# A change to a kernel

A Trainium2 kernel in raw Bass. Each change is traced through the code before it is run; then its result is given, and at the end why.

## The inputs

From the reference program:

~~~python
kernel_name = 'mk_macaron_d1_jaxref_r8_ac37a9'
_drawn_inputs = setup_inputs
def setup_inputs(seed: int=0):
    np.random.seed(seed)
    _w = jnp.asarray
    def _L0_attn_setup():
        import jax, jax.numpy as jnp
        import numpy as np
        D_MODEL = 128
        NUM_HEADS = 16
        D_K = D_MODEL // NUM_HEADS
        BATCH, SEQ = (2, 256)
        key = jax.random.key(seed)
        k = jax.random.split(key, 5)
        std = np.sqrt(2.0 / (D_MODEL + D_MODEL)).astype(np.float32)
        return {'x': jax.random.normal(k[0], (BATCH, SEQ, D_MODEL), dtype=jnp.float32), 'WQ': jax.random.normal(k[1], (D_MODEL, D_MODEL), dtype=jnp.float32) * std, 'WK': jax.random.normal(k[2], (D_MODEL, D_MODEL), dtype=jnp.float32) * std, 'WV': jax.random.normal(k[3], (D_MODEL, D_MODEL), dtype=jnp.float32) * std, 'WO': jax.random.normal(k[4], (D_MODEL, D_MODEL), dtype=jnp.float32) * std}
    _L0_attn_in = _L0_attn_setup()
    def _L0_ffn_setup():
        import jax, jax.numpy as jnp
        import numpy as np
        B, T, D, H, E, TOPK = (2, 256, 128, 256, 8, 2)
        key = jax.random.key(seed)
        ks = jax.random.split(key, 5)
        s_in = 1.0 / np.sqrt(D)
        s_hid = 1.0 / np.sqrt(H)
        return {'x': jax.random.normal(ks[0], (B, T, D), dtype=jnp.float32), 'gate_w': jax.random.normal(ks[1], (E, D), dtype=jnp.float32) * s_in, 'w1': jax.random.normal(ks[2], (E, H, D), dtype=jnp.float32) * s_in, 'w2': jax.random.normal(ks[3], (E, D, H), dtype=jnp.float32) * s_hid, 'w3': jax.random.normal(ks[4], (E, H, D), dtype=jnp.float32) * s_in}
    _L0_ffn_in = _L0_ffn_setup()
    _d = {'L0_attn_x': _L0_attn_in['x'], 'L0_attn_WQ': _L0_attn_in['WQ'], 'L0_attn_WK': _L0_attn_in['WK'], 'L0_attn_WV': _L0_attn_in['WV'], 'L0_attn_WO': _L0_attn_in['WO'], 'L0_ffn_gate_w': _L0_ffn_in['gate_w'], 'L0_ffn_w1': _L0_ffn_in['w1'], 'L0_ffn_w2': _L0_ffn_in['w2'], 'L0_ffn_w3': _L0_ffn_in['w3']}
    _x0 = _d['L0_attn_x']
    _d['L0_attn_x'] = jax.random.normal(jax.random.fold_in(jax.random.key(seed), 1), (16, 256, 128), dtype=_x0.dtype)
    del _x0
    return _d
def setup_inputs(seed=0):
    import zlib
    import numpy as np
    out = dict(_drawn_inputs(seed))
    spreads = {}
    factors = {}
    for name, (base, spread) in spreads.items():
        noise = np.random.default_rng([zlib.crc32(name.encode()), seed]).standard_normal(out[name].shape)
        drawn = base * np.exp(spread * noise) if base else spread * noise
        out[name] = jnp.asarray(drawn.astype(out[name].dtype))
    for name, factor in factors.items():
        out[name] = (out[name] * factor).astype(out[name].dtype)
    return out
~~~

## The kernel

This version passes the check below. Parts that the changes do not touch are left out, as marked.

~~~python
from contextlib import ExitStack
import numpy as np
import concourse.bass as bass
from concourse import mybir
F32 = mybir.dt.float32
F16 = mybir.dt.float16
BF16 = mybir.dt.bfloat16
I32 = mybir.dt.int32
ALU = mybir.AluOpType
ACT = mybir.ActivationFunctionType
AX = mybir.AxisListType
P = 128
D = 128
SEQ = 256
HEADS, DK = 16, 8
E, HID = 8, 256
TILES = 4
GTOK = TILES * P
CHUNKS = E * HID // P
LAG = 3
HG = 4
PAIRS = 8
HALF = 64
WSCALE = 256.0
EPS = 1e-5
NEG = -1.0e30
# ... lines 27 to 33 stand in the diff
RT = (24, 20)
# ... lines 35 to 59 stand in the diff
D_O = 1
def freed(n):
    return n + 1
def done(n, depth=0):
    return n + 1 + depth
def build_macaron(nc, x_in, w_up1, w_up3, w_down, w_small, out, batches):
    groups = batches * SEQ // GTOK
    assert groups == GROUPS and batches == 2 * GROUPS
    rows = [n * SLOTS for n in NT]
    sorted_x = [nc.dram_tensor(f"sorted_x{k}", (rows[k], 2 * D), F16, kind="Internal").ap() for k in range(2)]
    qk_rows = [nc.dram_tensor(f"qk_rows{k}", (P, 4, GTOK), F16, kind="Internal").ap() for k in range(2)]
    sorted_y = [nc.dram_tensor(f"sorted_y{k}", (rows[k], D), F32, kind="Internal").ap() for k in range(2)]
    ctx = ExitStack()
    with ctx:
        def sb(name, shape, dt):
            return ctx.enter_context(nc.sbuf_tensor(name, shape, dt))
        def sem(name):
            return ctx.enter_context(nc.semaphore(name))
        X = sb("X", [P, groups * TILES * D], F32)
        w1h = sb("w1h", [P, E * HID], F16)
        w1l = sb("w1l", [P, E * HID], F16)
        w3h = sb("w3h", [P, E * HID], F16)
        w3l = sb("w3l", [P, E * HID], F16)
        w2h = sb("w2h", [P, CHUNKS * D], F16)
        w2l = sb("w2l", [P, CHUNKS * D], F16)
        NSMALL = 4 * D + E
# ... lines 86 to 88 left out
        ident = sb("ident", [P, P], F32)
        ident_h = sb("ident_h", [P, P], F16)
        ident_b = sb("ident_b", [P, P], BF16)
        causal = sb("causal", [P, 4, P], BF16)
        causal_t = sb("causal_t", [P, 4, P], BF16)
        rank = sb("rank", [P, ALL, E], F32)
# ... lines 95 to 103 stand in the diff
        minus_half = sb("minus_half", [P, TILES], F32)
        rstd = sb("rstd", [P, TILES], F32)
        xn = sb("xn", [P, TILES, D], F32)
        xh = sb("xh", [P, 2, GTOK], F16)
        xl = sb("xl", [P, 2, GTOK], F16)
        r_stats = sb("r_stats", [P, 4, TILES, 6], F32)
# ... lines 110 to 112 left out
        r_xn = sb("r_xn", [P, TILES, D], F32)
        warm = sb("warm", [P, 2], F32)
        xs = sb("xs", [P, ALL, 2 * D], F16)
        xth = sb("xth", [P, 2, 2, GTOK], F16)
        logit = sb("logit", [P, ALL, E], F32)
        masked = sb("masked", [P, ALL, E], F32)
        score = sb("score", [P, ALL, E], F32)
        hot1 = sb("hot1", [P, ALL, E], F32)
        hot2 = sb("hot2", [P, ALL, E], F32)
# ... lines 122 to 134 stand in the diff
        weight = sb("weight", [P, 2, 2, ALL], F32)
        yg = sb("yg", [P, D_YG, 2, D], F32)
        qksplit = sb("qksplit", [P, 2, 4, GTOK], F16)
        zc = sb("zc", [P, 2, 2, PAIRS, GTOK], F16)
        yb = sb("yb", [P, D_IO, 2, D], F32)
        vaug = sb("vaug", [P, 2, TILES, HEADS, 32], F32)
# ... lines 141 to 147 left out
        on = sb("on", [P, 2, D], F32)
# ... lines 149 to 153 left out
        def part_of(n, shape, dt=F16):
            size = n * int(np.prod(shape)) // (1 if dt is F32 else 2)
            cols = pt_flat[:, taken[0]:taken[0] + size]
            taken[0] += size
            assert taken[0] <= D_PT * 3 * 512
            if dt is not F32:
                cols = cols.bitcast(dt)
            if len(shape) == 1:
                return cols.rearrange("p (n a) -> p n a", n=n)
            return cols.rearrange("p (n a b) -> p n a b", n=n, a=shape[0])
        silu = part_of(D_H, [2 * SLOTS], F32)
        prod = part_of(D_H, [2 * SLOTS], F32)
        hidh = part_of(D_HID, [2 * SLOTS])
        hidl = part_of(D_HID, [2 * SLOTS])
        xd = part_of(2, [2, SLOTS])
        xt = part_of(D_XT, [2, SLOTS])
        bank = ctx.enter_context(nc.psum_tensor("bank", [P, 8, 512], F32))
        B_H1, B_H3, B_T = 0, 2, 5
        B_Y = 4, 7
        B_S, B_ST, B_O = 0, 2, 5
        B_M0, B_M1 = 6, 7
        t_bank = bank[:, B_T, 0:SLOTS].bitcast(F16)
        def y_half(n):
            return bank[:, B_Y[n % 2], 0:2 * D]
        def rt_bank(g):
            return bank[:, B_H1 + g % 2, :].bitcast(F16)
        def rg_bank(g):
            return bank[:, B_H3 + g % 2, 0:TILES * E]
        x_loaded = [sem(f"x_loaded{g}") for g in range(GROUPS)]
        small_loaded = sem("small_loaded")
        w_loaded = [sem(f"w_loaded{k}") for k in range(12)]
        w_hi = sem("w_hi")
        w_lo = sem("w_lo")
# ... lines 187 to 206 left out
        hi_done = sem("hi_done")
        lo_done = sem("lo_done")
# ... lines 209 to 224 left out
        tiles_done = sem("tiles_done")
# ... lines 226 to 228 left out
        y_stored = [sem(f"y_stored{k}") for k in range(D_IO)]
# ... lines 230 to 240 left out
        m1_ready = sem("m1_ready")
        m1_freed = sem("m1_freed")
# ... lines 243 to 260 left out
        def unit_count(s, k):
            return s * (RT[0] // D_YG)
# ... lines 263 to 267 left out
        GATED = RT[1] // TILES
        assert batches == FIRST + 6
# ... lines 270 to 275 left out
            if isinstance(g, int) and (g < 2 or g == 2 and which < 3):
                return M0_ATT + 4 * g + which
            if isinstance(g, int) and g == groups - 1 and which == 3:
                return M0_ATT + 42
            return M0_ATT + 6 * g - 6 + which + (2 if which == 3 else 0)
# ... lines 281 to 286 stand in the diff
        def block_par(p, m):
            return (T_DENSE[p] + m) % 2
        def block_end(k):
            p = max(p for p in range(3) if T_DENSE[p] <= k)
            return U_DENSE[p] + E * (k - T_DENSE[p]) + E - 1
        def tile_unit(k):
            s = 1 if k >= Y_TILE[1] else 0
            return U_TILE[s] + k - Y_TILE[s]
# ... lines 295 to 317 left out
        def _(sp):
            xv = x_in.rearrange("(t p) d -> p t d", p=P)
            Xv = X[:, :].rearrange("p (t d) -> p t d", d=D)
# ... lines 321 to 325 left out
            def fill(k):
                sp.dma_start(sorted_x[k].rearrange("(t p) d -> p t d", p=P),
                             zeros[:, :].unsqueeze(1).broadcast_to([P, rows[k] // P, 2 * D])).then_inc(zeroed[k], 16)
# ... lines 329 to 334 left out
            def load(s, i):
                x, uses = x_place(s, i)
                k = Y_TILE[s] + i
                if k >= D_XT:
                    sp.wait_ge(h3_ready, done(tile_unit(k - D_XT)))
                sp.dma_start_transpose(xt[:, x], sorted_x[s][i * SLOTS:(i + 1) * SLOTS, :])\
                    .then_inc(xt_loaded[x], 16)
            def store(s, i):
                y, _ = y_place(s, i)
                sp.wait_ge(y_copied, done(Y_TILE[s] + i, D_Y))
                sp.dma_start(sorted_y[s][i * SLOTS:(i + 1) * SLOTS, :].rearrange("(u p) d -> p u d", p=P), yb[:, y])\
                    .then_inc(y_stored[y], 16)
# ... lines 347 to 352 left out
            def stack(g, par, half):
# ... lines 354 to 357 left out
                pairs = slice(4 * half, 4 * half + 4)
                for r, parts in enumerate((slice(1, 3), slice(1, 4, 2), slice(0, 3, 2))):
# ... lines 360 to 379 left out
            def experts(s):
                sp.wait_ge(scattered[s], 16 * 2 * RT[s])
                for i in range(D_XT):
                    load(s, i)
                for i in range(NT[s]):
                    if i + D_XT < NT[s]:
                        load(s, i + D_XT)
                    if i >= LAG:
                        store(s, i - LAG)
                    if s == 0 and i == NT[0] - LAG - 1:
                        keep_products(0, 0)
                    if s == 0 and i == NT[0] - LAG:
# ... lines 392 to 394 left out
                for i in range(NT[s] - LAG, NT[s]):
# ... lines 396 to 413 left out
            def routed_finished(g):
                sp.wait_ge(x_sum, 2 * (RT[0] + TILES * (g + 1)))
# ... lines 416 to 427 left out
            sp.wait_ge(out_done, 16 * (RT[1] // TILES + BLOCKS[1] + BLOCKS[2]))
        @block.gpsimd
        def _(pool):
            ps = nc.gpsimd
            ps.memset(zeros[:, :], 0.0).then_inc(consts, 1)
            ps.memset(minus_half[:, :], -0.5).then_inc(consts, 1)
            ps.memset(ident[:, :], 0.0).then_inc(consts, 1)
            pool.wait_ge(consts, 3)
            ps.affine_select(out=ident[:, :], in_=ident[:, :], compare_op=ALU.not_equal, fill=1.0, base=0,
                             pattern=[[-1, P]], channel_multiplier=1).then_inc(consts, 1)
            pool.wait_ge(consts, 4)
            ps.tensor_copy(ident_h[:, :], ident[:, :]).then_inc(consts, 1)
            ps.tensor_copy(ident_b[:, :], ident[:, :]).then_inc(consts, 1)
            def routing_constants():
                ps.iota(rank[:, :, :], pattern=[[0, ALL], [-1, E]], base=E, channel_multiplier=0,
                        allow_small_or_imprecise_dtypes=True).then_inc(consts, 1)
                ps.memset(ones_b[:, :], 1.0).then_inc(consts, 1)
# ... lines 445 to 453 stand in the diff
                pool.wait_ge(consts, 15)
                ps.affine_select(out=earlier[:, :], in_=earlier[:, :], compare_op=ALU.is_ge, fill=0.0,
                                 base=-1, pattern=[[1, P]], channel_multiplier=-1).then_inc(consts, 1)
                ps.affine_select(out=before[:, :, :], in_=before[:, :, :], compare_op=ALU.is_ge, fill=0.0,
                                 base=-1, pattern=[[1, E], [-1, E]], channel_multiplier=0).then_inc(consts, 1)
                ps.affine_select(out=causal[:, :, :], in_=causal[:, :, :], compare_op=ALU.is_ge, fill=NEG,
                                 base=0, pattern=[[0, 4], [-1, P]], channel_multiplier=1).then_inc(consts, 1)
                ps.affine_select(out=causal_t[:, :, :], in_=causal_t[:, :, :], compare_op=ALU.is_ge, fill=NEG,
                                 base=0, pattern=[[0, 4], [1, P]], channel_multiplier=-1).then_inc(consts, 1)
            def attention_constants():
                pool.wait_ge(w_lo, 13)
                for par in range(2):
                    ps.memset(zc[:, par, 0].rearrange("p a b -> p (a b)").bitcast(F32), 0.0)\
                        .then_inc(consts, 1)
                    ps.memset(zc[:, par, 1], 1.0).then_inc(consts, 1)
                ps.memset(vaug[:, :], 0.0).then_inc(vaug_set, 1)
                pool.wait_ge(vaug_set, 1)
                ps.memset(vaug[:, :, :, :, DK:DK + 1], 1.0).then_inc(vaug_set, 1)
            def layer_norm(n):
                hold(pool, ln_mean, TILES * (n + 1))
                ps.tensor_scalar(var_eps[:, :], meanvar[:, :, 1], EPS, None, ALU.add).then_inc(eps_added, 1)
                pool.wait_ge(eps_added, done(n))
                ps.tensor_tensor(rstd[:, :], var_eps[:, :], minus_half[:, :], ALU.pow).then_inc(rstd_done, 1)
            def route_norm(s, g, buf):
                n = GROUPS * s + g
                hold(pool, r_mean, TILES * (n + 1))
                ps.tensor_scalar(r_var_eps[:, buf, :], r_meanvar[:, buf, :, 1], EPS, None, ALU.add)\
                    .then_inc(r_eps_added, 1)
# ... lines 482 to 493 stand in the diff
                    pool.wait_ge(xs_lo, GROUPS * s + (R0[s] + RT[s]) // TILES)
                    pool.wait_ge(zeroed[s], 16)
                for k in ks:
                    if pace is not None:
                        pace(2 * t + k)
                    ps.indirect_dma_start(
                        out=sorted_x[s],
                        out_offset=bass.IndirectOffsetOnAxis(ap=row[:, s, k, t:t + 1], axis=0),
                        in_=xs[:, R0[s] + t, :], in_offset=None).then_inc(scattered[s], 16)
# ... lines 503 to 509 stand in the diff
                for k in ks:
                    ps.indirect_dma_start(
                        out=yg[:, t % D_YG, k, :], out_offset=None, in_=sorted_y[s],
                        in_offset=bass.IndirectOffsetOnAxis(ap=row[:, s, k, t:t + 1], axis=0))\
                        .then_inc(gathered[t % D_YG], 16)
# ... lines 515 to 517 left out
            for t in range(RT[0]):
# ... lines 519 to 522 left out
            def clamp(b, q):
                hold(pool, m_combined, done(b))
                ps.tensor_scalar(negmax_h[:, q % 2],
# ... lines 526 to 555 left out
            while sent < 2 * RT[1]:
                pool.wait_ge(hi_done, done(U_DENSE[1] + unit, D_H))
# ... lines 558 to 560 left out
            for t in range(RT[1]):
# ... lines 562 to 564 left out
        def _(act):
            s_ = nc.scalar
            act.sem_inc(silu_done, D_H)
            act.sem_inc(hi_done, D_H)
            act.sem_inc(y_copied, D_Y)
            for q in range(D_IO):
                act.sem_inc(y_stored[q], 16)
# ... lines 572 to 578 left out
            def rows_high(s, g):
                act.wait_ge(r_xn_done, TILES * (GROUPS * s + g + 1))
                s_.activation(xs[:, bass.ds(TILES * g, TILES), 0:D], r_xn[:, :, :], ACT.Copy)\
# ... lines 582 to 603 left out
            def hidden(n):
                act.wait_ge(h1_ready, done(n))
                act.wait_ge(prod_done, freed(n))
                s_.activation(silu[:, n % D_H], bank[:, B_H1 + n % 2, :], ACT.Silu, scale=1.0 / WSCALE)\
                    .then_inc(silu_done, 1)
            def hidden_high(n):
                act.wait_ge(prod_done, done(n, D_H))
                act.wait_ge(y_ready, freed(n))
                s_.activation(hidh[:, n % D_HID], prod[:, n % D_H], ACT.Copy).then_inc(hi_done, 1)
            def y_copy(s, i):
                y, uses = y_place(s, i)
                n = U_TILE[s] + i
                act.wait_ge(y_ready, done(n, D_HID))
                act.wait_ge(y_stored[y], 16 + 16 * uses)
                s_.activation(yb[:, y].rearrange("p a b -> p (a b)"), y_half(n), ACT.Copy)\
                    .then_inc(y_copied, 1)
            def first_units(n):
                for i in range(LAG):
                    hidden(n + i)
                    hidden_high(n + i)
            def experts(s, beside=None, dense_next=False):
                for i in range(NT[s]):
                    n = U_TILE[s] + i + LAG
                    y_copy(s, i)
                    if i + LAG < NT[s] or dense_next:
                        hidden(n)
                        if i + LAG == NT[s] - 1 and dense_next:
                            block_copy(2, 0)
                        hidden_high(n)
                    if beside:
                        beside(i + LAG)
            def dense(p, beside=None):
                for m in range(BLOCKS[p]):
                    final = m == BLOCKS[p] - 1
                    for e in range(E):
                        n = U_DENSE[p] + E * m + e + LAG
                        if not final or e + LAG < E or p < 2:
# ... lines 641 to 688 left out
            def step(b, q, G, prev=True, route=None):
                for u in range(PAIRS):
# ... lines 691 to 705 left out
                    if b == ROUTED and u == 3:
                        tanh(1, 0, RT[1])
# ... lines 708 to 724 left out
            def first_groups(slot):
                first = NT[0] - 6
# ... lines 727 to 756 left out
            for i in range(LAG):
                hidden(U_DENSE[1] + i)
                if i == 0:
                    o_high(M1_TAIL + 2)
                hidden_high(U_DENSE[1] + i)
# ... lines 762 to 765 left out
        def _(dve):
            v_ = nc.vector
            dve.sem_inc(prod_done, D_H)
            dve.sem_inc(lo_done, D_H)
# ... lines 770 to 774 left out
            def x_tile(t, n=1):
                return X[:, bass.ds(t * D, n * D)]
# ... lines 777 to 808 left out
            def rows_low(s, g):
                dve.wait_ge(xs_hi, GROUPS * s + g + 1)
                sl = bass.ds(TILES * g, TILES)
                v_.tensor_tensor(xs[:, sl, D:2 * D], r_xn[:, :, :], xs[:, sl, 0:D],
# ... lines 813 to 817 left out
            def logits(g):
                dve.wait_ge(m0_ready, done(m0_route(g) + 1))
                v_.tensor_copy(logit[:, bass.ds(TILES * g, TILES), :],
# ... lines 821 to 825 left out
            def bc(col, n):
                return col.unsqueeze(2).broadcast_to([P, n, E])
            links = [0]
            def link(ins):
                ins.then_inc(gate_step, 1)
                links[0] += 1
                dve.wait_ge(gate_step, links[0])
            def first(src, peak, which, hot, t0, n):
                ts = slice(t0, t0 + n)
                link(v_.tensor_reduce(top[:, peak, ts], src[:, ts, :], AX.X, ALU.max))
                link(v_.tensor_tensor(score[:, ts, :], src[:, ts, :], bc(top[:, peak, ts], n), ALU.is_equal))
                link(v_.tensor_tensor(score[:, ts, :], score[:, ts, :], rank[:, ts, :], ALU.mult))
                link(v_.tensor_reduce(top[:, which, ts], score[:, ts, :], AX.X, ALU.max))
                link(v_.tensor_tensor(hot[:, ts, :], score[:, ts, :], bc(top[:, which, ts], n), ALU.is_equal))
            def highest(t0, n):
                first(logit, 0, 1, hot1, t0, n)
            def second(t0, n, s=None):
                ts = slice(t0, t0 + n)
                link(v_.scalar_tensor_tensor(masked[:, ts, :], hot1[:, ts, :], NEG, logit[:, ts, :],
                                             ALU.mult, ALU.add))
                first(masked, 2, 3, hot2, t0, n)
                if s is not None:
                    routed = slice(R0[s], R0[s] + RT[s])
                    v_.tensor_tensor(chosen[:, RTMAX - RT[s]:RTMAX, :], hot1[:, routed, :], hot2[:, routed, :],
                                     ALU.add).then_inc(hot_done, 1)
                v_.tensor_tensor(top[:, 4, ts], top[:, 0, ts], top[:, 2, ts], ALU.subtract)\
                    .then_inc(gate_diff, 1)
            def places(s):
# ... lines 854 to 867 stand in the diff
                n = RT[s]
                dve.wait_ge(m0_freed, M0_SUMS[s] + 1)
                for k, hot in enumerate((hot1, hot2)):
                    link(v_.tensor_tensor(score[:, 0:n, :], hot[:, R0[s]:R0[s] + n, :], place[:, 0:n, :], ALU.mult))
# ... lines 872 to 879 stand in the diff
                v_.tensor_scalar(woffset[:, s, 0:n], expert[:, 0:n], float(HID), None, ALU.mult)\
                    .then_inc(tiles_done, 1)
            def weights(use, s, t0, n):
                ts = slice(t0, t0 + n)
                dve.wait_ge(gate_tanh, use + 1)
                link(v_.tensor_scalar(weight[:, s, 0, ts], top[:, 5, ts], 1.0, 0.25 / WSCALE,
                                      ALU.add, ALU.mult))
                link(v_.tensor_scalar(weight[:, s, 1, ts], top[:, 5, ts], -1.0, -0.25 / WSCALE,
                                      ALU.add, ALU.mult))
            def combine(p):
                n, s = DT[p], min(p, 1)
                ts, cs = slice(D0[p], D0[p] + n), slice(C0[p], C0[p] + n)
                link(v_.tensor_tensor(comb[:, cs, :], hot1[:, ts, :], bc(weight[:, s, 0, ts], n), ALU.mult))
                link(v_.tensor_tensor(score[:, ts, :], hot2[:, ts, :], bc(weight[:, s, 1, ts], n), ALU.mult))
                v_.tensor_tensor(comb[:, cs, :], comb[:, cs, :], score[:, ts, :], ALU.add)\
                    .then_inc(comb_done, 1)
            def low_part(n):
                q = n % D_HID
                dve.wait_ge(hi_done, done(n, D_H))
                dve.wait_ge(y_ready, freed(n))
                v_.tensor_tensor(hidl[:, q], prod[:, n % D_H], hidh[:, q], ALU.subtract)\
                    .then_inc(lo_done, 1)
            def product(n):
                dve.wait_ge(h3_ready, done(n))
                dve.wait_ge(silu_done, done(n, D_H))
                dve.wait_ge(hi_done, freed(n))
                dve.wait_ge(lo_done, freed(n))
                v_.scalar_tensor_tensor(prod[:, n % D_H], bank[:, B_H3 + n % 2, :], 1.0 / WSCALE,
                                        silu[:, n % D_H], ALU.mult, ALU.mult).then_inc(prod_done, 1)
            def add(s, t, buf, uses):
                dve.wait_ge(gathered[buf], 32 * (unit_count(s, buf) + uses + 1))
                tile = R0[s] + t
                for k in range(2):
                    v_.scalar_tensor_tensor(x_tile(tile), yg[:, buf, k, :],
                                            weight[:, s, k, bass.ds(tile, 1)],
                                            x_tile(tile), ALU.mult, ALU.add).then_inc(x_sum, 1)
                    dve.wait_ge(x_sum, 2 * (RT[0] * s + t) + k + 1)
            def dense_add(s, m, e):
                n = U_DENSE[s] + E * m + e
# ... lines 919 to 921 left out
                for u in range(2):
# ... lines 923 to 926 left out
                    v_.scalar_tensor_tensor(x_tile(D0[s] + 2 * m + u), y[:, u * D:(u + 1) * D],
                                            comb[:, C0[s] + 2 * m + u, e:e + 1],
                                            x_tile(D0[s] + 2 * m + u), ALU.mult, ALU.add)\
                        .then_inc(xd_sum if u == 0 else y_added, 1)
            def experts(s, beside=None, dense_next=False):
                for i in range(LAG, NT[s]):
                    low_part(U_TILE[s] + i - 1)
                    product(U_TILE[s] + i)
                    if beside:
                        beside(i)
                low_part(U_TILE[s] + NT[s] - 1)
                if dense_next:
                    for i in range(LAG):
                        if i > 0:
                            low_part(U_DENSE[2] + i - 1)
                        product(U_DENSE[2] + i)
            def dense(s, beside=None):
                for m in range(BLOCKS[s]):
                    for e in range(E):
                        n = U_DENSE[s] + E * m + e
                        if m < BLOCKS[s] - 1 or e < E - LAG or s < 2:
                            low_part(n + LAG - 1)
                            product(n + LAG)
                        elif e == E - LAG:
                            low_part(n + LAG - 1)
# ... lines 952 to 954 left out
            def weight_low(k):
                cols = slice(k * 512, (k + 1) * 512)
                for n, (hi, lo) in enumerate(((w1h, w1l), (w3h, w3l), (w2h, w2l))):
                    dve.wait_ge(w_hi, 2 + 3 * k + n)
                    v_.scalar_tensor_tensor(lo[:, cols], wstage[:, 3 * k + n, :], WSCALE, hi[:, cols],
# ... lines 960 to 986 left out
            for i in range(LAG):
# ... lines 988 to 1001 left out
            def row_max(b, q, k, b0=B_S):
                dve.wait_ge(s_ready, done(PAIRS * b + k))
                v_.tensor_reduce(negmax[:, q % 2, k],
                                 bank[:, b0:b0 + 2, 0:384].rearrange("p a (s k) -> p a s k", k=P),
                                 AX.X, ALU.max, negate=True).then_inc(s_reduced, 1)
# ... lines 1007 to 1010 left out
            def o_norm(b, u0, qb):
# ... lines 1012 to 1016 left out
                v_.tensor_tensor(on[:, qb, :].rearrange("p (h d) -> p h d", d=DK), view[:, :, 0:DK],
                                 rden[:, qb, :].unsqueeze(2).broadcast_to([P, HEADS, DK]), ALU.mult)\
# ... lines 1019 to 1022 left out
            def x_add(b, u0, tail=False):
                dve.wait_ge(m1_ready, done(u0 + (3 if tail else 4)))
                v_.scalar_tensor_tensor(x_tile(2 * (b - 1), 2), bank[:, B_M1, 0:2 * D], 1.0 / WSCALE,
                                        x_tile(2 * (b - 1), 2), ALU.mult, ALU.add).then_inc(m1_freed, 1)
            def step(b, q, G, prev=True, adds=(), route=None, buf=None):
                first = late(b) > 0
                odd = q % 2 == 1
                for k in range(PAIRS):
# ... lines 1031 to 1041 left out
                    if first and k in (1, 2):
                        for t in (2 * k - 2, 2 * k - 1):
                            add(0, t, t, 0)
# ... lines 1045 to 1049 left out
                    if k in (5, 7) and adds:
                        add(0, *adds[k // 7])
# ... lines 1052 to 1064 left out
                    if isinstance(b, int) and b == ROUTED:
                        if k == 0:
                            dve.wait_ge(m0_freed, m0_route(GATED - 1) + 2)
                            highest(0, RT[1])
                        if k == 1:
                            second(0, RT[1], 1)
# ... lines 1071 to 1076 left out
                        if k == 7:
                            weights(1, 1, 0, RT[1])
# ... lines 1079 to 1114 left out
            def first_groups(slot):
                first = NT[0] - 8
# ... lines 1117 to 1149 left out
            product(U_DENSE[1])
            o_low(batches)
            low_part(U_DENSE[1])
            product(U_DENSE[1] + 1)
            x_add(batches, M1_TAIL, tail=True)
            low_part(U_DENSE[1] + 1)
            product(U_DENSE[1] + 2)
# ... lines 1157 to 1174 left out
            def late_adds(unit):
                for t in range(RT[1]):
                    if unit == 7 + 13 * t // 10:
                        add(1, t, t % D_YG, t // D_YG)
# ... lines 1179 to 1184 left out
        def _(pe):
# ... lines 1186 to 1188 left out
            def x_transpose(n, use):
# ... lines 1190 to 1192 left out
                for t in range(TILES):
                    last = t_.transpose(bank[:, B_M0, t * P:(t + 1) * P], xn[:, t, :], ident[:, :])
                last.then_inc(m0_ready, 1)
            def split_product(dst, ah, al, bh, bl):
                t_.matmul(dst, ah, bh, start=True, stop=False)
                t_.matmul(dst, ah, bl, start=False, stop=False)
                return t_.matmul(dst, al, bh, start=False, stop=True)
            def transposes(dst, g, halves=range(2)):
                for h in halves:
                    for t in range(TILES):
                        c0 = h * GTOK + t * P
                        last = t_.transpose(dst[:, c0:c0 + P],
                                            xs[:, bass.ds(TILES * g + t, 1), h * D:(h + 1) * D]
                                            .rearrange("p a b -> p (a b)"), ident_h[:, :])
                return last
            def gates(into, buf):
                gate = slice(4 * D, 4 * D + E)
                for t in range(TILES):
# ... lines 1211 to 1215 left out
                    last = t_.matmul(dst, xl_, wsl[:, gate], start=False, stop=True)
                return last
# ... lines 1218 to 1227 left out
            def transpose_rows(g, halves=range(2)):
# ... lines 1229 to 1233 left out
                last = transposes(bank[:, B_M0, :].bitcast(F16), g, halves)
                if 1 in halves:
                    last.then_inc(m0_ready, 1)
# ... lines 1237 to 1239 left out
            def sums(s):
                n = RT[s]
# ... lines 1242 to 1245 left out
                t_.matmul(dst, earlier[:, :], chosen[:, RTMAX - n:, :], start=True, stop=False,
                          skip_group_check=True)
                for t in range(n):
                    last = t_.matmul(dst[:, (t + 1) * E:], ones_b[:, :],
                                     chosen[:, RTMAX - n + t, :].unsqueeze(1).broadcast_to([P, n - t, E]),
                                     start=False, stop=t == n - 1, skip_group_check=True)
                last.then_inc(m0_ready, 1)
            def block_parts(p, m):
                if T_DENSE[p] + m > 0:
                    pe.wait_ge(t_copied, T_DENSE[p] + m)
                for h in range(2):
                    for u in range(2):
                        c0 = h * SLOTS + u * P
                        last = t_.transpose(t_bank[:, c0:c0 + P],
# ... lines 1260 to 1272 stand in the diff
                for ready, read, b0, wh, wl in ((h1_ready, silu_done, B_H1, w1h, w1l),
                                                (h3_ready, prod_done, B_H3, w3h, w3l)):
                    pe.wait_ge(read, freed(n))
                    for c in range(2):
                        cols = slice(e * HID + c * P, e * HID + (c + 1) * P)
                        last = split_product(bank[:, b0 + n % 2, c * SLOTS:(c + 1) * SLOTS],
                                             wh[:, cols], wl[:, cols], xd[:, par, 0], xd[:, par, 1])
                    last.then_inc(ready, 1)
                    if between is not None and ready is h1_ready:
                        between()
            def tile_up(s, i, between=None):
                n = U_TILE[s] + i
                x, uses = x_place(s, i)
                pe.wait_ge(xt_loaded[x], 16 * (uses + 1))
# ... lines 1287 to 1303 stand in the diff
                for u in range(2):
# ... lines 1305 to 1311 stand in the diff
                        last = t_.matmul(dst, hl, w2h[:, cols], start=False, stop=c == 1)
                last.then_inc(y_ready, 1)
            def tile_down(s, i):
# ... lines 1315 to 1332 stand in the diff
                                if dense_next and i + LAG == NT[s] - 1 else None)
                    elif dense_next:
                        dense_up(2, 0, i + LAG - NT[s])
                    if beside:
                        beside(i + LAG)
            def dense(p, beside=None):
                for m in range(BLOCKS[p]):
                    final = m == BLOCKS[p] - 1
                    for e in range(E):
                        x, later = divmod(e + LAG, E)
# ... lines 1343 to 1357 left out
            gate_first(GROUPS - 1)
            pe.wait_ge(consts, 19)
            sums(0)
            block_parts(0, 0)
            pe.wait_ge(rg_copied, GROUPS)
# ... lines 1363 to 1371 stand in the diff
            WQ, WK, WV, WO = (slice(k * D, (k + 1) * D) for k in range(4))
            def project(G, par, which):
                use = m0_use(G, 1 + which)
                pe.wait_ge(m0_freed, use)
                if which < 2:
                    w = (WQ, WK)[which]
                    last = split_product(bank[:, B_M0, :], wsh[:, w], wsl[:, w], xh[:, par, :], xl[:, par, :])
                else:
                    for t in range(TILES):
                        toks = slice(t * P, (t + 1) * P)
                        last = split_product(bank[:, B_M0, toks], xh[:, par, toks], xl[:, par, toks],
                                             wsh[:, WV], wsl[:, WV])
                last.then_inc(m0_ready, 1)
            def side(a):
                return slice(HALF * a, HALF * (a + 1))
            def score_products(b, q, u, G_z=None, b0=B_S, spare=0):
# ... lines 1388 to 1392 left out
                for qb in range(2):
                    q0 = e * SEQ + qb * P
                    for a in range(2):
                        rows = slice(HALF * a, HALF * (a + 1) - 1)
                        t_.matmul(bank[:, b0 + a, qb * P:(qb + 1) * P + qb * P],
# ... lines 1398 to 1401 left out
            def score_masks(b0=B_S):
                for a in range(2):
                    last = t_.matmul(causal_ends(bank[:, b0 + a, :]), ident_b[:, :], causal[:, 0:2, :],
                                     start=False, stop=True, skip_group_check=True)
                last.then_inc(s_ready, 1)
            def score_t_products(b, q, u):
# ... lines 1408 to 1411 left out
                for kb in range(2):
                    k0 = e * SEQ + kb * P
                    for a in range(2):
                        t_.matmul(bank[:, B_ST + a, kb * SEQ:SEQ + kb * P], zc[side(a), par, 1, u, k0:k0 + P],
                                  zc[side(a), par, 0, u, k0:(e + 1) * SEQ],
                                  start=kb == 0, stop=False, skip_group_check=True)
            def score_t_masks():
                for a in range(2):
                    last = t_.matmul(causal_ends(bank[:, B_ST + a, :]), ident_b[:, :], causal_t[:, 0:2, :],
                                     start=False, stop=True, skip_group_check=True)
                last.then_inc(st_ready, 1)
            def max_transpose(b, q, use):
# ... lines 1424 to 1427 left out
                for qb in range(2):
                    last = t_.transpose(dst[:, qb * P:(qb + 1) * P], negmax_h[:, q % 2, qb, :], ident_h[:, :])
                last.then_inc(m1_ready, 1)
            def values(b, q, hg):
# ... lines 1432 to 1441 left out
                for j in range(4):
                    last = t_.matmul(bank[32 * j:32 * j + 32, B_O, c0 + P:c0 + SEQ],
# ... lines 1444 to 1446 left out
                last.then_inc(pv_done, 1)
            def o_back(b, q, u0, qb):
# ... lines 1449 to 1451 left out
                for hg in range(HG):
                    last = t_.transpose(bank[:, B_M1, hg * P:(hg + 1) * P],
                                        ot[:, (q - 1) % 2, hg, qb * P:(qb + 1) * P], ident[:, :])
                last.then_inc(m1_ready, 1)
            def o_transpose(use):
                pe.wait_ge(m1_freed, use)
                for qb in range(2):
                    last = t_.transpose(bank[:, B_M1, qb * P:(qb + 1) * P], on[:, qb, :], ident[:, :])
                last.then_inc(m1_ready, 1)
            def o_project(use):
                pe.wait_ge(m1_freed, use)
                for qb in range(2):
                    toks = slice(qb * P, (qb + 1) * P)
                    last = split_product(bank[:, B_M1, toks], oh[:, toks], ol[:, toks], wsh[:, WO], wsl[:, WO])
                last.then_inc(m1_ready, 1)
# ... lines 1467 to 1509 left out
            def first_groups(slot):
                first = NT[0] - 6
# ... lines 1512 to 1523 left out
            for k in range(AHEAD):
                score_products(1, 1, k, None, score_banks(k), 1)
                score_masks(score_banks(k))
                if k == 1:
                    pe.wait_ge(vaug_set, 2)
                    pe.wait_ge(y_copied, done(NT[0] - 1, D_Y))
                    max_transpose(0, 0, 0)
# ... lines 1531 to 1542 stand in the diff
            dense_up(1, 0, 1)
            o_project(M1_TAIL + 3)
            dense_up(1, 0, 2)
            def last_group(unit):
                if unit == 4:
                    transpose_rows(GROUPS - 1)
# ... lines 1549 to 1554 left out
def kernel(L0_attn_x, L0_attn_WQ, L0_attn_WK, L0_attn_WV, L0_attn_WO, L0_ffn_gate_w, L0_ffn_w1,
# ... lines 1556 to 1560 left out
    assert (seq, d) == (SEQ, D)
    w1 = np.asarray(L0_ffn_w1).reshape(E * HID, D).T
    w3 = np.asarray(L0_ffn_w3).reshape(E * HID, D).T
    w2 = np.asarray(L0_ffn_w2).transpose(0, 2, 1).reshape(CHUNKS, P, D).transpose(1, 0, 2).reshape(P, -1)
    small = np.concatenate([np.asarray(w) for w in (L0_attn_WQ, L0_attn_WK, L0_attn_WV, L0_attn_WO)]
                           + [np.asarray(L0_ffn_gate_w).T], axis=1)
    arrays = dict(zip(_INS, (np.ascontiguousarray(a) for a in (x.reshape(-1, D), w1, w3, w2, small))))
    nc = bacc.Bacc("TRN2", target_bir_lowering=False, num_devices=1)
    args = [nc.dram_tensor(n, arrays[n].shape, F32, kind="ExternalInput").ap() for n in _INS]
    out = nc.dram_tensor("out", (batches * SEQ, D), F32, kind="ExternalOutput").ap()
    build_macaron(nc, *args, out, batches)
    r = run_bass_kernel_spmd(nc, [arrays], core_ids=[0])
    return r.results[0]["out"].reshape(batches, SEQ, D)
~~~

## The check

Each version is built for the chip and then run in the instruction-level simulator with its race detector on. The run must end, and the outputs must be finite and agree with the reference within bounds. A version can fail by a data race, a semaphore race, a deadlock, NaN or inf, wrong values, a read of memory that it has not written, or a refusal by the build. The simulator fills memory that was never written with NaN and refuses most reads of bytes that still belong to an earlier tile.

## Change 1, to the kernel above

~~~diff
--- before.py
+++ after.py
@@ -27,7 +27,6 @@
 MLIMIT = 60000.0
 SM_SCALE = DK ** -0.5
 SLOTS = 256
-SUB = SLOTS // 2
 GROUPS = 8
 ALL = GROUPS * TILES
 R0 = (8, 0)
@@ -35,25 +34,22 @@
 D0 = (0, 20, 24)
 DT = (8, 4, 8)
 BLOCKS = tuple(n // 2 for n in DT)
-NSUB = tuple((2 * n * P + E * (SUB - 1)) // SUB for n in RT)
-NT = tuple(-(-n // 2) for n in NSUB)
+NT = tuple((2 * n * P + E * (SLOTS - 1)) // SLOTS for n in RT)
 NTMAX = max(NT)
 RTMAX = max(RT)
-ESUBS = RTMAX * P // SUB
+ETILES = RTMAX * P // SLOTS
 U_DENSE = (0, E * BLOCKS[0] + NT[0], E * (BLOCKS[0] + BLOCKS[1]) + sum(NT))
 U_TILE = tuple(U_DENSE[s] + E * BLOCKS[s] for s in range(2))
 T_DENSE = (0, BLOCKS[0], BLOCKS[0] + BLOCKS[1])
 Y_TILE = (0, NT[0])
 Y_DENSE = (0, E * BLOCKS[0], E * (BLOCKS[0] + BLOCKS[1]))
 C0 = (0, 0, DT[1])
-assert not any(n % 4 for n in U_DENSE + U_TILE + Y_TILE)
 D_H = 2
 D_HID = 4
 D_Y = 2
 D_IO = 4
 D_YG = 4
 D_XT = 6
-COLUMNS = 40
 D_S = 1
 D_ST = 1
 D_PT = 4
@@ -95,9 +91,9 @@
         earlier = sb("earlier", [P, P], BF16)
         ones_b = sb("ones_b", [P, P], BF16)
         zeros = sb("zeros", [P, 2 * D], F16)
-        bounds = sb("bounds", [P, E, ESUBS], F32)
+        bounds = sb("bounds", [P, E, ETILES], F32)
         before = sb("before", [P, E, E], F32)
-        sub_no = sb("sub_no", [P, 2 * NTMAX, E - 1], F32)
+        tile_no = sb("tile_no", [P, NTMAX, E - 1], F32)
         stats = sb("stats", [P, TILES, 6], F32)
         meanvar = sb("meanvar", [P, TILES, 2], F32)
         var_eps = sb("var_eps", [P, TILES], F32)
@@ -122,13 +118,13 @@
         comb = sb("comb", [P, DT[1] + DT[2], E], F32)
         top = sb("top", [P, 6, ALL], F32)
         chosen = sb("chosen", [P, RTMAX + 1, E], BF16)
-        over = sb("over", [P, E, ESUBS], F32)
-        nsubs = sb("nsubs", [P, E], F32)
+        over = sb("over", [P, E, ETILES], F32)
+        ntiles = sb("ntiles", [P, E], F32)
         shares = sb("shares", [P, E, E], F32)
         start = sb("start", [P, E], F32)
-        passed = sb("passed", [P, 2 * NTMAX, E - 1], F32)
-        expert = sb("expert", [P, 2 * NTMAX], F32)
-        woffset = sb("woffset", [P, 2, 2 * NTMAX], I32)
+        passed = sb("passed", [P, NTMAX, E - 1], F32)
+        expert = sb("expert", [P, NTMAX], F32)
+        woffset = sb("woffset", [P, 2, NTMAX + 1], I32)
         place = sb("place", [P, RTMAX, E], F32)
         rowf = sb("rowf", [P, 2, RTMAX], F32)
         row = sb("row", [P, 2, 2, RTMAX], I32)
@@ -281,6 +277,8 @@
         def y_place(s, i):
             k = Y_TILE[s] + i
             return k % D_IO, k // D_IO
+        def stores(s, y):
+            return (sum(NT[:s + 1]) + D_IO - 1 - y) // D_IO
         def x_place(s, i):
             k = Y_TILE[s] + i
             return k % D_XT, k // D_XT
@@ -445,9 +443,9 @@
                 ps.memset(earlier[:, :], 1.0).then_inc(consts, 1)
                 ps.memset(chosen[:, RTMAX, :], 0.0).then_inc(consts, 1)
                 ps.memset(before[:, :, :], 1.0).then_inc(consts, 1)
-                ps.iota(bounds[:, :, :], pattern=[[0, E], [SUB, ESUBS]], base=0, channel_multiplier=0,
+                ps.iota(bounds[:, :, :], pattern=[[0, E], [SLOTS, ETILES]], base=0, channel_multiplier=0,
                         allow_small_or_imprecise_dtypes=True).then_inc(consts, 1)
-                ps.iota(sub_no[:, :, :], pattern=[[1, 2 * NTMAX], [0, E - 1]], base=0, channel_multiplier=0,
+                ps.iota(tile_no[:, :, :], pattern=[[1, NTMAX], [0, E - 1]], base=0, channel_multiplier=0,
                         allow_small_or_imprecise_dtypes=True).then_inc(consts, 1)
                 ps.memset(causal[:, :, :], 0.0).then_inc(consts, 1)
                 ps.memset(causal_t[:, :, :], 0.0).then_inc(consts, 1)
@@ -482,12 +480,12 @@
                 pool.wait_ge(r_eps_added, done(n))
                 ps.tensor_tensor(r_rstd[:, buf, :], r_var_eps[:, buf, :], minus_half[:, :], ALU.pow)\
                     .then_inc(r_rstd_done, 1)
-            FREE = 12
+            FREE = 8
             def batch_pace(b, u):
                 pool.wait_ge(st_ready, done(PAIRS * b + u))
             def first_pace(n):
                 if n >= FREE and n % 2 == 0:
-                    pool.wait_ge(hi_done, done((n - FREE) * 14 // 18, D_H))
+                    pool.wait_ge(hi_done, done((n - FREE) * 7 // 10, D_H))
             def scatter(s, t, pace=None, ks=range(2)):
                 if t == 0 and 0 in ks:
                     pool.wait_ge(rows_done, s + 1)
@@ -503,7 +501,7 @@
             def gather(s, t, ks=range(2)):
                 if t == 0 and 0 in ks:
                     for y in range(D_IO):
-                        pool.wait_ge(y_stored[y], 16 + 16 * (sum(NT[:s + 1]) // D_IO))
+                        pool.wait_ge(y_stored[y], 16 + 16 * stores(s, y))
                 before_this = RT[0] * s + t - D_YG
                 if before_this >= 0:
                     pool.wait_ge(x_sum, 2 * (before_this + 1))
@@ -854,14 +852,14 @@
                 n = RT[s]
                 dve.wait_ge(m0_ready, done(M0_SUMS[s]))
                 total = bank[:, B_M0, n * E:(n + 1) * E]
-                link(v_.tensor_tensor(over[:, :, :], total.unsqueeze(2).broadcast_to([P, E, ESUBS]),
+                link(v_.tensor_tensor(over[:, :, :], total.unsqueeze(2).broadcast_to([P, E, ETILES]),
                                       bounds[:, :, :], ALU.is_gt))
-                link(v_.tensor_reduce(nsubs[:, :], over[:, :, :], AX.X, ALU.add))
-                link(v_.tensor_tensor(shares[:, :, :], nsubs[:, :].unsqueeze(1).broadcast_to([P, E, E]),
+                link(v_.tensor_reduce(ntiles[:, :], over[:, :, :], AX.X, ALU.add))
+                link(v_.tensor_tensor(shares[:, :, :], ntiles[:, :].unsqueeze(1).broadcast_to([P, E, E]),
                                       before[:, :, :], ALU.mult))
                 link(v_.tensor_reduce(start[:, :], shares[:, :, :], AX.X, ALU.add))
                 v_.scalar_tensor_tensor(place[:, 0:n, :],
-                                        start[:, :].unsqueeze(1).broadcast_to([P, n, E]), float(SUB),
+                                        start[:, :].unsqueeze(1).broadcast_to([P, n, E]), float(SLOTS),
                                         bank[:, B_M0, 0:n * E].rearrange("p (a b) -> p a b", b=E),
                                         ALU.mult, ALU.add).then_inc(m0_freed, 1)
             def rows_of_tokens(s):
@@ -872,8 +870,8 @@
                     link(v_.tensor_reduce(rowf[:, k, 0:n], score[:, 0:n, :], AX.X, ALU.add))
                 v_.tensor_scalar(row[:, s, :, 0:n], rowf[:, :, 0:n], 1.0, None, ALU.mult).then_inc(rows_done, 1)
             def tile_experts(s):
-                n = 2 * NT[s]
-                link(v_.tensor_tensor(passed[:, 0:n, :], sub_no[:, 0:n, :],
+                n = NT[s]
+                link(v_.tensor_tensor(passed[:, 0:n, :], tile_no[:, 0:n, :],
                                       start[:, 1:E].unsqueeze(1).broadcast_to([P, n, E - 1]),
                                       ALU.is_ge))
                 link(v_.tensor_reduce(expert[:, 0:n], passed[:, 0:n, :], AX.X, ALU.add))
@@ -1260,13 +1258,13 @@
                                             xs[:, bass.ds(D0[p] + 2 * m + u, 1), h * D:(h + 1) * D]
                                             .rearrange("p a b -> p (a b)"), ident_h[:, :])
                 last.then_inc(t_ready, 1)
-            column_regs = [pe.alloc_register(f"weight_column{k}") for k in range(COLUMNS)]
-            columns = [None] * (2 * NTMAX)
-            def weight_columns(s, k0, k1):
-                r0 = k0 % COLUMNS
-                pe.load(column_regs[r0:r0 + k1 - k0], woffset[0:1, s, k0:k1])
-                for k in range(k0, k1):
-                    columns[k] = pe.snap(column_regs[k % COLUMNS], min_val=0, max_val=(E - 1) * HID)
+            column_regs = [pe.alloc_register(f"weight_column{k}") for k in range(NTMAX)]
+            columns = [None] * NTMAX
+            def weight_columns(s):
+                n = NT[s]
+                pe.wait_ge(tiles_done, s + 1)
+                pe.load(column_regs[:n], woffset[0:1, s, 0:n])
+                columns[:n] = [pe.snap(r, min_val=0, max_val=(E - 1) * HID) for r in column_regs[:n]]
             def dense_up(p, m, e, between=None):
                 n, par = U_DENSE[p] + E * m + e, block_par(p, m)
                 pe.wait_ge(t_copied, done(T_DENSE[p] + m))
@@ -1287,17 +1285,14 @@
                 for ready, read, b0, wh, wl in ((h1_ready, silu_done, B_H1, w1h, w1l),
                                                 (h3_ready, prod_done, B_H3, w3h, w3l)):
                     pe.wait_ge(read, freed(n))
-                    for u in range(2):
-                        for c in range(2):
-                            cols = bass.ds(columns[2 * i + u] + c * P, P)
-                            s0 = c * SLOTS + u * SUB
-                            toks = slice(u * SUB, (u + 1) * SUB)
-                            last = split_product(bank[:, b0 + n % 2, s0:s0 + SUB], wh[:, cols], wl[:, cols],
-                                                 xt[:, x, 0, toks], xt[:, x, 1, toks])
+                    for c in range(2):
+                        cols = bass.ds(columns[i] + c * P, P)
+                        last = split_product(bank[:, b0 + n % 2, c * SLOTS:(c + 1) * SLOTS],
+                                             wh[:, cols], wl[:, cols], xt[:, x, 0], xt[:, x, 1])
                     last.then_inc(ready, 1)
                     if between is not None and ready is h1_ready:
                         between()
-            def down(n, offsets):
+            def down(n, offset):
                 q = n % D_HID
                 pe.wait_ge(hi_done, done(n, D_H))
                 pe.wait_ge(lo_done, done(n, D_H))
@@ -1305,7 +1300,7 @@
                     dst = y_half(n)[:, u * D:(u + 1) * D]
                     for c in range(2):
                         toks = slice(c * SLOTS + u * P, c * SLOTS + (u + 1) * P)
-                        cols = bass.ds(offsets[u] + c * D, D)
+                        cols = bass.ds(offset + c * D, D)
                         hh, hl = hidh[:, q, toks], hidl[:, q, toks]
                         t_.matmul(dst, hh, w2h[:, cols], start=c == 0, stop=False)
                         t_.matmul(dst, hh, w2l[:, cols], start=False, stop=False)
@@ -1315,18 +1310,16 @@
                 if i < 2:
                     pe.wait_ge(y_added, done(Y_DENSE[s + 1] - 2 + i, D_Y))
                 pe.wait_ge(y_copied, freed(Y_TILE[s] + i))
-                down(U_TILE[s] + i, columns[2 * i:2 * i + 2])
+                down(U_TILE[s] + i, columns[i])
             def dense_down(p, m, e):
                 if p == 1 and m == 0 and e == 1:
                     pe.wait_ge(m1_freed, M1_TAIL + 4)
                 if p == 2 and m == 0 and e < 2:
                     pe.wait_ge(y_copied, done(Y_TILE[1] + NT[1] - 2 + e, D_Y))
                 pe.wait_ge(y_added, freed(Y_DENSE[p] + E * m + e))
-                down(U_DENSE[p] + E * m + e, [e * HID] * 2)
+                down(U_DENSE[p] + E * m + e, e * HID)
             def experts(s, beside=None, dense_next=False):
                 for i in range(NT[s]):
-                    if 2 * (i + LAG) == COLUMNS < 2 * NT[s]:
-                        weight_columns(s, COLUMNS, 2 * NT[s])
                     tile_down(s, i)
                     if i + LAG < NT[s]:
                         tile_up(s, i + LAG, (lambda: block_parts(2, 0))
@@ -1363,9 +1356,7 @@
             for i in range(LAG):
                 pe.wait_ge(w_lo, 4 + 3 * (i // 2))
                 dense_up(0, 0, i)
-            pe.wait_ge(tiles_done, 1)
-            for k in range(0, COLUMNS, COLUMNS // 2):
-                weight_columns(0, k, k + COLUMNS // 2)
+            weight_columns(0)
             pe.wait_ge(w_lo, 13)
             dense(0)
             pe.wait_ge(m0_freed, M0_ATT)
@@ -1531,12 +1522,10 @@
             for b in range(batches):
                 step(b, b % 4, b // 2, prev=b > 0, route=b // 2 - 1 if b % 2 and b > 1 else None)
             values(batches - 1, 3, 3)
-            pe.wait_ge(tiles_done, 2)
-            weight_columns(1, 0, COLUMNS // 2)
+            weight_columns(1)
             o_back(batches, 0, M1_TAIL, 0)
             block_parts(1, 0)
             o_back(batches, 0, M1_TAIL, 1)
-            weight_columns(1, COLUMNS // 2, COLUMNS)
             pe.wait_ge(exp_done, done(PAIRS * batches - 1, D_ST))
             dense_up(1, 0, 0)
             o_transpose(M1_TAIL + 2)
~~~

### Trace

1. The hunks, in order.
- `SUB` goes.
- `NT` is computed with `SLOTS`. `ESUBS` becomes `ETILES`. The assertion on `n % 4` of `U_DENSE`, `U_TILE`, `Y_TILE` goes, and so does `COLUMNS`.
- `bounds` and `tile_no` are resized.
- `over`, `passed`, `expert`, `woffset` are resized, and `nsubs` becomes `ntiles`.
- `stores(s, y)` is added.
- Both iotas change step or count.
- `FREE` and the `first_pace` ratio change (`hi_done`).
- `gather` waits for `stores` (`y_stored`).
- `places` and `tile_experts` work in whole tiles.
- `weight_columns` now loads a whole stage into registers and holds the `tiles_done` wait.
- `tile_up` uses one column per tile, banks 0 to 3.
- `down` takes one offset, banks 4 and 7. Its callers follow.
- The mid-stage register load in `experts` goes. The calls at both stages become one each.

2. Constants. Before, NSUB = (7160//128, 6136//128) = (55, 47) and NT = (28, 24). After, NT = (8184//256, 7160//256) = (31, 27). BLOCKS = (4, 2, 4). `U_DENSE` goes from (0, 60, 100) to (0, 32+31 = 63, 48+58 = 106). `U_TILE` goes from (32, 76) to (32, 79). `Y_TILE` goes from (0, 28) to (0, 31). `Y_DENSE` stays (0, 32, 48). So 63, 79 and 31 are odd, which the removed assertion forbade.

3. Are 31 tiles enough? The sum of ceil(c/256) over 8 experts with 6144 rows is at most (6144 + 8*255)//256 = 31. For stage 1 it is 27. One expert can hold at most 24*128 = 3072 rows, which is 12 tiles, and `ETILES` is 12 with bounds 0 to 2816. `ALU.is_gt` counts ceil(total/256). `place` is then start*256 plus the position, at most 31*256 - 1, inside `rows[0]` = 7936. `fill` uses 7936/128 = 62 blocks. This closes.

4. Expert of a tile: `passed` compares `tile_no` with `start[:, 1:E]` and sums to 0..7. `woffset` is that times 256, at most 1792, equal to `max_val`. Up columns are offset + c*128. Down columns are e*256 + c*128, the layout of `w2` chunk 2e+c. All 128 tokens of either half belong to the tile's one expert. This closes.

5. Registers: 31 are allocated instead of 40, and `pe.load` reads `woffset[0:1, s, 0:n]`, with n = 31 and then 27. `tile_experts` writes `0:n` and increments `tiles_done`; the load waits `tiles_done >= s + 1`. The old loads took at most 20 at once. Nothing printed limits the count of one load, so this remains a small uncertainty. Stage 1 reloads the registers after experts(0) in PE program order, and `columns` is rewritten by new snaps. No buffer or wait goes missing.

6. Stores. `y_place` gives k % 4. After stage 0, k runs 0..30: y=0 has 0,4,..,28 = 8 stores and y=3 has 3,..,27 = 7. `stores(0,0)` = 34//4 = 8 and `stores(0,3)` = 31//4 = 7. At 58 in all: y=0 gives 61//4 = 15, y=1 gives 15, y=2 gives 59//4 = 14, y=3 gives 14, and these match k = 0..57. With the initial 16, the waits are exact and reachable. This closes.

7. Pacing. The last even n is 46: (46-8)*7//10 = 26, so `hi_done` for unit 26. That is a dense(0) unit (0..31), and `experts(0)` comes after these. PE's dense(0) does not wait for scatters in the printed lines. No cycle appears.

8. Bank parity inside the tile stage. `y_half(n)` takes `B_Y[n % 2]`, banks 4 and 7. `tile_down(0, i)` is unit 32+i. For i=0 it waits for `y_added` of dense y index 30, unit 30, bank 4, as unit 32. For i=2, `y_copied` freed(2) = 3 with 2 initial means copy 0 is done, bank 4 again. In stage 1, unit 79 is bank 7 and the earlier dense unit is 77 (index Y_DENSE[2]-2 = 46, unit 63+14 = 77), bank 7. `dense_down(2,0,e)` is unit 106+e and waits for copy Y_TILE[1]+25+e, unit 104+e, the same bank. These differences are relative and survive odd bases.

9. Is there a place where the parity is tied to a fixed bank? `B_M1` = 7 belongs to attention. `dense_down` has `if p == 1 and m == 0 and e == 1: pe.wait_ge(m1_freed, M1_TAIL + 4)`. Before, unit 60+e gave e=0 bank 4 and e=1 bank 7, so the wait stood before the first use of bank 7. After, unit 63 (e=0) has 63 % 2 = 1, bank 7. Unit 64 (e=1) is bank 4. The wait now guards the wrong unit.

10. Who still uses bank 7 then? PE runs `o_project(M1_TAIL + 3)`, writing `bank[:, B_M1, 0:256]`, then `dense_up(1, 0, 2)`, then later the first `dense_down(1,0,0)`. DVE's `x_add(batches, M1_TAIL, tail=True)` waits `m1_ready >= done(M1_TAIL + 3)`, reads `bank[:, B_M1, 0:2 * D]`, and increments `m1_freed` to M1_TAIL+4. `dense_down(1,0,0)` writes bank 7 columns 0:256 with `start=c == 0`: the same bytes.

11. Does another wait order the read first? `dense_down(1,0,0)` waits `y_added >= freed(32)` = 33, old dense adds; `hi_done >= done(63, 2)` = 66, from ACT; and `lo_done >= 66`, from `low_part(63)`. DVE order is `product(63)`, `o_low`, `low_part(63)`, `product(64)`, `x_add`, `low_part(64)`. So `low_part(63)` completes before `x_add` is even started.

12. Could a PE wait between the two give the order? `dense_up(1,0,2)`, n=65, waits `prod_done >= 66`, which with 2 initial is product 63. If `dense_up(1,0,3)`, n=66, precedes the down (lines 1343-1357 are left out), it waits `prod_done >= 67`, product 64, still ahead of `x_add`. `silu_done` comes from ACT; `silu` of 64 needs no product later than 63, which `hidden_high(63)` ahead of it waits for. `block_parts(1, 1)`, if placed there, waits on `t_copied`; where that copy stands is not printed. Nothing printed covers `x_add`, and the wait written for exactly this purpose stands at e=1.

13. The Trainium skill's PSUM page states that a TensorE write and a VectorE read of one bank and quadrant at once raise a collision, and that the chip does not arbitrate. Here the bytes are also the same, so the matmul could overwrite the last batch's projection before it is added to X.

14. Other places where attention shares banks with the end of experts(0): `score_banks(k)` and the waits in `first_groups` are left out, so an added hazard there cannot be judged. `max_transpose(0,0,0)` into bank 7 waits for all tile copies, `y_copied` done(30, 2), and is safe for either parity. Space shrinks: `bounds` and `over` halve, and `tile_no` and `passed` go from 56 to 31 rows.

15. Weighing: routing arithmetic, store counts and register use close. The odd `U_DENSE[1]` = 63 moves the first tail dense output to bank 7, one unit ahead of its guard, against the DVE read in `x_add`. The missing order holds on every schedule for a race detector; wrong values would be only its possible consequence. The forecast is a data race on PSUM bank 7.

Verdict before the run: it fails with a data race (chance of passing: 6 in 100).

### Result

The version failed with a data race.

~~~text
PsumBankConflict: PSUM bank conflict (core 0): PE WRITE(bank) and the earlier DVE READ(bank) both use PSUM bank 7, partitions 0-31, and nothing orders them: the earlier instruction is DVE instruction #900 and engine PE is only synchronized with DVE instructions through #898.
Prior Instruction I-5292 : DVE TensorScalarPtr wait:S[m1_ready]>=83 out=[dt.float32@X_set+3840:[[4096, 128], [1, 256]]] in=[dt.float32@bank_set+3584:[[4096, 128], [1, 256]], 0.00390625, dt.float32@X_set+3840:[[4096, 128], [1, 256]]] op0=AluOpType.mult reverse0=False op1=AluOpType.add reverse1=False apply_transpose=False is_tensor_scalar_addr=False is_scalar_tensor_tensor=True is_tensor_tensor_scan=False negate_second_output=False  update:S[m1_freed]++1
Current Instruction I-12833 :  PE Matmult wait:S[lo_done]>=66 out=[dt.float32@bank_set+3584:[[4096, 128], [1, 128]]] in=[dt.float16@w2h_set:[[2048, 128], [1, 128]], dt.float16@pt_set+5632:[[12288, 128], [1, 128]]] start_tensor_calc=True stop_tensor_calc=False tile_size=(128, 128) tile_position=(0, 0) 
~~~

## Trying a fix

Step 9 found it: DVE #900 is `x_add`, waiting `m1_ready` 83 and reading bank 7; PE's write is unit 63's first down matmul, whose `lo_done` 66 reaches only #898. The `m1_freed` guard must stand at `e == 0`; every later unit then inherits it.

~~~diff
--- before.py
+++ after.py
@@ -1313,5 +1313,5 @@
                 down(U_TILE[s] + i, columns[i])
             def dense_down(p, m, e):
-                if p == 1 and m == 0 and e == 1:
+                if p == 1 and m == 0 and e == 0:
                     pe.wait_ge(m1_freed, M1_TAIL + 4)
                 if p == 2 and m == 0 and e < 2:
~~~

PE waits for `m1_freed` from `x_add` before unit 63 writes bank 7. `x_add` needs `o_project` and products 63 and 64, whose up matmuls all precede this down in PE order, so no cycle appears. Other bank pairings in the printed lines are relative to the unit. What remains is a fault later in the run, in the odd-based second stage or in left-out lines, hidden by this early stop. Chance of passing: 86 in 100.

The patched version passed the check.

The run confirms the cause in simulation, though not on a chip: with the guard at `e == 0`, no second fault appeared. The patch cures the fault, because unit 63 is the first tail unit on bank 7 and later units follow it in PE order. It gives up the old overlap of the first tail down product with `x_add`. With unit 63 on bank 7 that order is needed. The guard at `e == 0` is safe for either parity of `U_DENSE[1]`: with an even base, unit `e == 1` would be the first on bank 7 and would follow the guard in PE order, so the wait would only stand one unit earlier than needed.

## Why change 1 failed

The deciding rule is in the message and the Trainium skill's PSUM page: two engines on one bank and quadrant must be ordered, because the chip does not arbitrate. Before the change, the even base gave `e == 0` bank 4, so a guard one trip later was early enough. On the chip the result can be harmed by a collision, which raises an error and can give wrong data, or by the projection being overwritten before it is added.

The trace in hindsight. The forecast was right, and by the real cause. Steps 9 to 11 decided it, and they hold. The message confirms the bank, the `lo_done` wait and the missing order; the place of the `m1_freed` wait is read from the code, and moving it was enough to pass.

Step 12 rested partly on the left-out dense loop; the message shows that nothing there covered `x_add`. Step 5 left open how many registers one load may take; the build and the patched version settle that for the builder and simulator. Step 14 left the banks of `first_groups` unjudged; the patched version shows no conflict there in simulation.

To carry over. When a change alters how many units precede a phase, recompute each unit's bank from its new base and check that any wait tied to a fixed trip, such as `e == 1`, still precedes the first write to the shared bank. A removed divisibility assertion on those bases marks where to look.
